# A change to a kernel

A Trainium2 kernel in raw Bass. Each change is traced through the code before it is run; then its result is given, and at the end why.

## The inputs

From the reference program:

~~~python
kernel_name = 'mk_flamingo_gated_d4_seqx_r8_16d327'
~~~

The reference program's inputs, by name, type and shape:

~~~text
x: float32 [4, 512, 128]
ctx_1024: float32 [4, 77, 128]
mask_SxS2_bk0: bool [512, 77]
mask_BxS2_ik0: int32 [4, 77]
mask_BxS2_if1: int32 [4, 77]
g_xattn: float32 [4]
g_ffn: float32 [4]
L0_xattn_Wq: float32 [128, 128]
L0_xattn_bq: float32 [128]
L0_xattn_Wk: float32 [128, 128]
L0_xattn_bk: float32 [128]
L0_xattn_Wv: float32 [128, 128]
L0_xattn_bv: float32 [128]
L0_xattn_Wo: float32 [128, 128]
L0_xattn_bo: float32 [128]
L0_ffn_Win: float32 [128, 64]
L0_ffn_bin_: float32 [64]
L0_ffn_W1: float32 [64, 16]
L0_ffn_b1: float32 [64, 16]
L0_ffn_W2: float32 [64, 16]
L0_ffn_b2: float32 [64]
L0_ffn_Wout: float32 [64, 128]
L0_ffn_bout: float32 [128]
L1_xattn_Wq: float32 [128, 128]
L1_xattn_bq: float32 [128]
L1_xattn_Wk: float32 [128, 128]
L1_xattn_bk: float32 [128]
L1_xattn_Wv: float32 [128, 128]
L1_xattn_bv: float32 [128]
L1_xattn_Wo: float32 [128, 128]
L1_xattn_bo: float32 [128]
L1_xattn_w1: float32 [64, 3]
L1_xattn_b1: float32 [64]
L1_xattn_w2: float32 [64, 64]
L1_xattn_b2: float32 [64]
L1_xattn_w3: float32 [1, 64]
L1_xattn_b3: float32 [1]
L1_ffn_router_w: float32 [128, 4]
L1_ffn_router_b: float32 [4]
L1_ffn_w1: float32 [4, 128, 512]
L1_ffn_w3: float32 [4, 128, 512]
L1_ffn_w2: float32 [4, 512, 128]
L2_xattn_Wq: float32 [128, 128]
L2_xattn_bq: float32 [128]
L2_xattn_Wk: float32 [128, 128]
L2_xattn_bk: float32 [128]
L2_xattn_Wv: float32 [128, 128]
L2_xattn_bv: float32 [128]
L2_xattn_Wo: float32 [128, 128]
L2_xattn_bo: float32 [128]
L2_ffn_gate_w: float32 [8, 128]
L2_ffn_rms_w: float32 [128]
L2_ffn_W1: float32 [8, 352, 128]
L2_ffn_W2: float32 [8, 352, 128]
L2_ffn_W3: float32 [8, 128, 352]
L3_xattn_W: float32 [128, 128]
L3_xattn_diagonal: float32 [128]
L3_ffn_W_experts: float32 [8, 128, 128]
L3_ffn_b_experts: float32 [8, 128]
L3_ffn_W_router: float32 [8, 128]
L3_ffn_b_router: float32 [8]
~~~

## The kernel

This version passes the check below. Parts that the changes do not touch are left out, as marked.

~~~python
import math
from contextlib import ExitStack
import concourse.bass as bass
from concourse import mybir
F32 = mybir.dt.float32
F32R = mybir.dt.float32r
BF16 = mybir.dt.bfloat16
ALU = mybir.AluOpType
ACT = mybir.ActivationFunctionType
AX = mybir.AxisListType
P = 128
T = 4
N = P * T
B = 4
STREAMS = 2
S2 = 77
H = 16
HD = 8
G = 4
J = H // G
ROOT = float(HD) ** -0.5
OFF = float(2.0 ** 100)
PAD = -3.0e38
# ... lines 24 to 28 left out
MOE1 = 4
F1 = 512
MOE2 = 8
# ... lines 32 to 37 stand in the diff
def kind(u):
    return "AF"[(u // STREAMS) % 2] + str(u // STREAMS // 2)
def pieces(width):
    return [(o, min(P, width - o)) for o in range(0, width, P)]
class Signal:
    def __init__(self, sem, seen, counts, name):
        self.sem, self.counts = sem, counts.setdefault(name, {})
        self.seen, self.total = seen.get(name, {}), 0
    def up(self, *key, by=1):
        self.total += by
        self.counts[key] = self.total
        return (self.sem, by)
    def at(self, *key):
        return (self.sem, self.seen[key] if self.seen else 1)
def build(nc, a, out, seen, counts):
    with ExitStack() as ctx:
        sems = []
        def sb(name, shape, dt=F32):
            return ctx.enter_context(nc.sbuf_tensor(name, shape, dt))
        def sig(name):
            s = ctx.enter_context(nc.semaphore(name))
            sems.append(s)
            return Signal(s, seen, counts, name)
# ... lines 61 to 67 stand in the diff
        onesb = sb("onesb", [1, P], BF16)
        minus_half = sb("minus_half", [P, T])
        gates_col = sb("gates_col", [P, 2, LAYERS])
        graw = sb("graw", [P, 2, LAYERS])
        WqR = [sb(f"WqR{l}", [P, G, 4 * 32]) for l in range(3)]
        WkR = [sb(f"WkR{l}", [P, G, 4 * 32]) for l in range(3)]
# ... lines 74 to 76 left out
        bcol = sb("bcol", [P, 3, 2, G])
# ... lines 78 to 92 left out
        m1_w1 = sb("m1_w1", [P, MOE1, F1])
        m1_w3 = sb("m1_w3", [P, MOE1, F1])
        m1_w2 = sb("m1_w2", [P, MOE1, F1 // P, P])
        m2_router = sb("m2_router", [P, MOE2])
        m2_rms = sb("m2_rms", [P, 1])
        m2_w1 = sb("m2_w1", [P, MOE2 * F2])
        m2_w2 = sb("m2_w2", [P, MOE2 * F2])
        m2_w3 = sb("m2_w3", [P, MOE2, 3, P])
# ... lines 101 to 107 stand in the diff
            def tmp(name, shape, dt=F32):
                return pro.enter_context(nc.sbuf_tensor(name, shape, dt))
            nat1 = [tmp(f"nat1{i}", [P, P]) for i in range(3)]
# ... lines 111 to 132 left out
            landed = {n: sig("landed_" + n) for n in ("small", "gates", "turn", "m2", "rest", "mask")}
# ... lines 134 to 162 left out
            def _(sp):
                for l in (0, 2):
                    for n, w in (("Wq", Wq), ("Wk", Wk), ("Wv", Wv), ("Wo", Wo)):
                        sp.dma_start(w[l][:], a[f"L{l}_xattn_{n}"]).then_inc(*landed["small"].up(by=16))
                for l in range(3):
                    for n, row in (("bq", brow[0:1, 0, l, :]), ("bk", brow[0:1, 1, l, :]),
                                   ("bv", rows[0:1, 0, l, :]), ("bo", rows[0:1, 1, l, :])):
                        sp.dma_start(row, a[f"L{l}_xattn_{n}"].rearrange("(o n) -> o n", o=1)) \
                            .then_inc(*landed["small"].up(by=16))
                for src, dst in ((a["L3_xattn_diagonal"], diag), (a["L1_xattn_b1"], t_b1), (a["L1_xattn_b2"], t_b2),
                                 (a["L0_ffn_b2"], f0_b2), (a["L0_ffn_bout"], f0_bout), (a["L2_ffn_rms_w"], m2_rms)):
                    sp.dma_start(dst[:], src.rearrange("(n o) -> n o", o=1)).then_inc(*landed["small"].up(by=16))
                sp.dma_start(t_w3[:], a["L1_xattn_w3"].rearrange("o n -> n o")).then_inc(*landed["small"].up(by=16))
                sp.dma_start(t_b3[:], a["L1_xattn_b3"].partition_broadcast(S2)).then_inc(*landed["small"].up(by=16))
                sp.dma_start(nat_in[:], a["L0_ffn_Win"]).then_inc(*landed["small"].up(by=16))
                sp.dma_start(f0_wout[:], a["L0_ffn_Wout"]).then_inc(*landed["small"].up(by=16))
                for c in range(C0):
                    sp.dma_start(f0_out[:, c, :],
                                 a["L0_ffn_Wout"][c * 8:c * 8 + 8, :].unsqueeze(1).to_broadcast([8, I0, P])) \
                        .then_inc(*landed["small"].up(by=16))
# ... lines 183 to 189 stand in the diff
                    .then_inc(*landed["rest"].up("all", by=16))
                for name in ("small", "rest", "gates"):
                    sp.wait_ge(*landed[name].at("all"))
            @block.scalar
            def _(act):
                act.dma_start(graw[:, 0, :], a["g_xattn"].partition_broadcast(P)).then_inc(*landed["gates"].up(by=16))
                act.dma_start(graw[:, 1, :], a["g_ffn"].partition_broadcast(P)).then_inc(*landed["gates"].up("all", by=16))
                act.dma_start(m8[:], a["mask_SxS2_bk0"].rearrange("(p t) k -> p t k", t=T)) \
                    .then_inc(*landed["mask"].up("all", by=16))
                for i, n in enumerate(("Wq", "Wk", "Wv")):
                    act.dma_start(nat1[i][:], a[f"L1_xattn_{n}"]).then_inc(*landed["turn"].up(by=16))
                act.dma_start(nat3x[:], a["L3_xattn_W"]).then_inc(*landed["turn"].up(by=16))
                act.dma_start(natwo[:], a["L1_xattn_Wo"]).then_inc(*landed["turn"].up(by=16))
                act.dma_start(nat_t1[:], a["L1_xattn_w1"]).then_inc(*landed["turn"].up(by=16))
                act.dma_start(nat_t2[:], a["L1_xattn_w2"]).then_inc(*landed["turn"].up(by=16))
                act.dma_start(nat_r[:, 0, :], a["L2_ffn_gate_w"]).then_inc(*landed["turn"].up(by=16))
                act.dma_start(nat_r[:, 1, :], a["L3_ffn_W_router"]).then_inc(*landed["turn"].up(by=16))
                for i, n in enumerate(("W1", "b1", "W2")):
                    act.dma_start(nat_f0[:, i, :], a[f"L0_ffn_{n}"].rearrange("(c m) i -> c (m i)", c=C0)) \
                        .then_inc(*landed["turn"].up(by=16))
                act.dma_start(nat_bin[:], a["L0_ffn_bin_"].rearrange("(c m) -> c m", c=C0)) \
                    .then_inc(*landed["turn"].up("all", by=16))
                act.dma_start(nat_e[:], a["L3_ffn_W_experts"].rearrange("e o i -> o e i")).then_inc(*landed["m2"].up(by=16))
                act.dma_start(nat_m1[:], a["L2_ffn_W1"].rearrange("e n d -> (e n) d").rearrange("(c p) d -> p c d", p=P)) \
                    .then_inc(*landed["m2"].up(by=16))
                act.dma_start(nat_m2[:], a["L2_ffn_W2"].rearrange("e n d -> (e n) d").rearrange("(c p) d -> p c d", p=P)) \
                    .then_inc(*landed["m2"].up(by=16))
                act.dma_start(nat_m3[:], a["L2_ffn_W3"].rearrange("e m n -> m e n")).then_inc(*landed["m2"].up("all", by=16))
                act.wait_ge(*landed["gates"].at("all"))
# ... lines 219 to 227 left out
            def _(pool):
# ... lines 229 to 232 left out
                pool.memset(onesb[:], 1.0).then_inc(*zeroed.up("all"))
                pool.wait_ge(*zeroed.at("all"))
                pool.affine_select(out=ident[:], in_=ident[:], compare_op=ALU.not_equal, fill=1.0, base=0,
                                   pattern=[[-1, P]], channel_multiplier=1).then_inc(*const.up("ident"))
                pool.affine_select(out=quad_b[:], in_=quad[:], compare_op=ALU.is_ge, fill=0.0, base=0,
                                   pattern=[[-32, 4], [-HD, J]], channel_multiplier=1).then_inc(*const.up("quad_low"))
                pool.wait_ge(*const.at("quad_low"))
                pool.affine_select(out=quad[:], in_=quad_b[:], compare_op=ALU.is_ge, fill=0.0, base=HD - 1,
                                   pattern=[[32, 4], [HD, J]], channel_multiplier=-1).then_inc(*const.up("quad"))
            @block.vector
            def _(dve):
                dve.wait_ge(*zeroed.at("all"))
                dve.wait_ge(*landed["mask"].at("all"))
                dve.tensor_copy(mf[:], m8[:]).then_inc(*folded.up("mask8"))
                dve.wait_ge(*folded.at("mask8"))
                dve.tensor_scalar(mf[:], mf[:], -1.0, OFF, ALU.add, ALU.mult).then_inc(*folded.up("mask"))
                dve.wait_ge(*folded.at("mask"))
                dve.tensor_copy(mask_q[:], mf[:])
                dve.wait_ge(*landed["turn"].at("all"))
                dve.tensor_tensor(nat_f0[:, 3, :].rearrange("c (m i) -> c m i", i=I0),
                                  nat_f0[:, 0, :].rearrange("c (m i) -> c m i", i=I0),
                                  nat_bin[:].unsqueeze(2).to_broadcast([C0, M0 // C0, I0]), ALU.mult) \
                    .then_inc(*folded.up("binw"))
                dve.wait_ge(*folded.at("binw"))
# ... lines 257 to 263 stand in the diff
                    if i % 2 == 0:
                        dve.wait_ge(*turned.at(i))
                        for n, (src, dst, at) in enumerate(row):
                            k, m = src.shape
                            op = dve.tensor_copy(dst, bank[i % 8][0:m, at:at + k])
                        op.then_inc(*keptD.up(i))
                dve.wait_ge(*landed["small"].at("all"))
# ... lines 271 to 284 left out
            def _(pe):
                pe.wait_ge(*const.at("ident"))
                for i, (load, row) in enumerate(groups):
                    pe.wait_ge(*landed[load].at("all"))
# ... lines 289 to 301 left out
                pe.wait_ge(*landed["small"].at("all"))
                for l in range(3):
                    for i in range(2):
                        for g in range(G):
                            c = (l * 2 + i) * G + g
                            for q in range(4):
                                pe.matmul(bank[0][32 * q:32 * q + 32, c:c + 1], brow[0:1, i, l, 32 * g:32 * g + 32],
                                          ones[0:1, 0:1], start=True, stop=True, tile_position=(0, 32 * q))
                pe.matmul(bank[0][:, 24:25], f0_wout[:], f0_b2[:], start=True, stop=True)
                for f in range(3):
                    op = pe.matmul(bank[1][:, f * 64:(f + 1) * 64], ident[0:3, f:f + 1].to_broadcast([3, P]), t_w1T[:], start=True, stop=True)
                op.then_inc(*turned.up("columns"))
# ... lines 314 to 320 stand in the diff
    t_w1b, t_b1, t_b2, t_w2T, t_w3, t_b3 = (v[n] for n in ("t_w1b", "t_b1", "t_b2", "t_w2T", "t_w3", "t_b3"))
    f0_in, f0_out, f0_cols, f0_bias = (v[n] for n in ("f0_in", "f0_out", "f0_cols", "f0_bias"))
# ... lines 323 to 328 stand in the diff
        return [sb(f"{name}{s}", shape, dt) for s in range(STREAMS)]
    x = two("x", [P, T, P])
    ctxn = two("ctxn", [S2, P])
    ctxT = two("ctxT", [P, S2])
    xf = two("xf", [P, N])
# ... lines 334 to 345 stand in the diff
    mr_f = two("mr_f", [1, 2, S2])
    mr = two("mr", [1, 2, S2], BF16)
    ksum = two("ksum", [P, G])
    lg = two("lg", [P, T, LG])
# ... lines 350 to 357 stand in the diff
    xn = sb("xn", [P, T, P])
    Ksp = sb("Ksp", [P, G, S2])
    qsum = sb("qsum", [P, G])
    NPT = 6
    PT = [sb(f"PT{i}", [S2, N]) for i in range(NPT)]
    Os = sb("Os", [P, 2, N])
# ... lines 364 to 374 left out
    pk = sb("pk", [P, G])
# ... lines 376 to 381 left out
     at_s, lps, lg_s, less, ge, gps, gT_s, wbps, xw_s, chk, chkA, chkV, fps, oT_s, ft, x2_s, x3_s, stored) = (
# ... lines 383 to 417 left out
    it = ctx.enter_context(nc.Fori(0, B // STREAMS))
    with nc.Block() as block:
        @block.sync
        def _(sp):
            for s in range(STREAMS):
                sp.dma_start(x[s][:], xv[it, s]).then_inc(*in_x[s].up("all", by=16))
                sp.dma_start(ctxn[s][:], cv[it, s]).then_inc(*in_ctx[s].up("all", by=16))
                for i, m in enumerate((ik, jf)):
                    sp.dma_start(mk_i[s][:, i:i + 1], m[it, s].rearrange("(k o) -> k o", o=1)).then_inc(*in_mask[s].up(i, 0, by=16))
                    sp.dma_start(mr_i[s][:, i, :], m[it, s].rearrange("(o k) -> o k", o=1)).then_inc(*in_mask[s].up(i, 1, by=16))
            for s in range(STREAMS):
                sp.wait_ge(*done_x.at(UNITS - STREAMS + s))
                sp.dma_start(ov[it, s], x[s][:]).then_inc(*stored.up(s, by=16))
            sp.wait_ge(*stored.at(STREAMS - 1))
        @block.gpsimd
        def _(pool):
            def pre(u):
# ... lines 435 to 439 left out
                if k == "F2":
                    pool.wait_ge(*rs_s.at(u))
                    pool.tensor_tensor(rstd[s][:, 2, :], rstd[s][:, 1, :], rstd[s][:, 1, :], ALU.mult).then_inc(*rs_s.up(u, "sq"))
                    pool.wait_ge(*rs_s.at(u, "sq"))
                    pool.tensor_tensor(rstd[s][:, 2, :], rstd[s][:, 2, :], mv[s][:, :, 1], ALU.mult).then_inc(*rs_s.up(u, "ms"))
# ... lines 445 to 448 left out
                for _ in range(steps_pre(k)):
                    yield
# ... lines 451 to 462 stand in the diff
            def pre(u):
                s, k = u % STREAMS, kind(u)
                l = int(k[1])
                def normalized():
                    act.wait_ge(*xT_ps.at(u, T - 1))
                    act.activation(xf[s][:], bank[4][:], ACT.Copy, scale=m2_rms[:, 0:1] if k == "F2" else 1.0) \
                        .then_inc(*xf_s.up(u))
                if k in MHA:
                    if k == "A0":
                        act.wait_ge(*ctx_ps.at(s))
                        act.activation(ctxT[s][:], bank[4][:, 0:S2], ACT.Copy).then_inc(*ctx_t.up(s))
                    yield
                    if u >= 1 and kind(u - 1) == k:
                        act.wait_ge(*kt_s.at(u - 1, J - 1))
                    act.wait_ge(*kps.at(u))
                    for g in range(G):
                        act.activation(Ksp[:, g, :].bitcast(F32R), bank[4][:, g * S2:(g + 1) * S2], ACT.Identity,
                                       bias=bcol[:, l, 1, g:g + 1], accum_out=ksum[s][:, g:g + 1]).then_inc(*ksp.up(u, g))
# ... lines 481 to 485 left out
                    act.wait_ge(*zero_s.at(s))
                    act.activation(VP[s][:, :, 0:HD] if l != 2 else VM[s][:, :, 0:HD],
                                   bank[4][0:S2, 0:P].rearrange("p (h d) -> p h d", d=HD), ACT.Copy,
                                   scale=mk[s][:, 1:2] if l == 2 else 1.0).then_inc(*vp_s.up(u))
# ... lines 490 to 497 stand in the diff
                            act.wait_ge(*esub.at(u, n))
                            act.activation(Eb[:, n % 2, :], Eb[:, n % 2, :], ACT.Exp, scale=ROOT).then_inc(*eexp.up(u, n))
# ... lines 500 to 502 left out
                    if l == 1:
# ... lines 504 to 506 left out
                        act.activation(hid[:, 0, :], bank[0][0:64, 0:H], ACT.Gelu, bias=t_b1[:, 0:1]).then_inc(*tact.up(u, 0))
                        yield
                        act.wait_ge(*tps.at(u, 1))
                        act.activation(hid[:, 1, :], bank[1][0:64, 0:H], ACT.Gelu, bias=t_b2[:, 0:1]).then_inc(*tact.up(u, 1))
                        yield
                        act.wait_ge(*temp.at(u, "clip"))
                        act.activation(invt[:, 1, :], invt[:, 0, :], ACT.Exp, scale=-1.0).then_inc(*tact.up(u, 2))
# ... lines 514 to 520 stand in the diff
                    yield
                    normalized()
                    yield
# ... lines 524 to 527 left out
                    act.activation(x1r[s], bank[0][:], ACT.Relu).then_inc(*qhi.up(u, 0))
# ... lines 529 to 531 left out
                    act.activation(nmT3[s][:], bank[4][0:1, :], ACT.Copy).then_inc(*nmT_s.up(u))
                    yield
                else:
# ... lines 535 to 538 left out
                    if k in router:
                        E = router[k][2]
                        act.wait_ge(*less.at(u))
                        act.activation(gw[s][:, :, 0:E], gw[s][:, :, 0:E], ACT.Exp).then_inc(*ge.up(u))
# ... lines 543 to 549 stand in the diff
                l = int(k[1])
                if k in MHA:
                    def copy_out(g):
# ... lines 553 to 555 left out
                        act.activation(Os[:, g % 2, :], bank[6 + g % 2][:], ACT.Copy).then_inc(*os_s.up(u, g))
                    for h in range(H):
                        act.wait_ge(*st.at(u, h))
                        if h >= NPT:
                            act.wait_ge(*ops.at(u, (h - NPT) // J))
                        if l == 1:
                            act.wait_ge(*temp.at(u, "invt"))
                        act.activation(PT[h % NPT][:], bank[2 + h % 2][0:S2, :], ACT.Exp,
                                       scale=invt[:, 2, h:h + 1] if l == 1 else ROOT,
                                       bias=mk[s][:, 2:3] if l == 2 else 0.0).then_inc(*pt.up(u, h))
# ... lines 566 to 572 left out
                    act.activation(attT[:], bank[6][:], ACT.Copy).then_inc(*at_s.up(u))
# ... lines 574 to 576 left out
                if k == "A3":
                    act.wait_ge(*st.at(u, 0))
                    act.activation(PT[0][:], bank[2][0:S2, :], ACT.Exp, bias=mk[s][:, 3:4]).then_inc(*pt.up(u, 0))
# ... lines 580 to 583 left out
                if k == "F0":
                    for c in range(C0):
# ... lines 586 to 588 left out
                        act.activation(hb[c % 3][:], bank[(2, 3, 6)[c % 3]][:], ACT.Relu, scale=f0_cols[:, 0, c:c + 1],
                                       bias=f0_cols[:, 1, c:c + 1]).then_inc(*chkA.up(u, c))
# ... lines 591 to 610 left out
        def _(dve):
            def pre(u):
                s, k = u % STREAMS, kind(u)
                l = int(k[1])
                def statistics():
                    if u < STREAMS:
                        dve.wait_ge(*in_x[s].at("all"))
# ... lines 618 to 625 left out
                def masks():
# ... lines 627 to 638 left out
                    dve.wait_ge(*zero_s.at(s))
                    dve.tensor_copy(VM[s][:, :, HD:HD + 1], mk[s][:, 1:2].unsqueeze(2).to_broadcast([S2, H, 1])) \
                        .then_inc(*msk.up("all", s))
                def normalize():
# ... lines 643 to 645 left out
                    for t in range(T):
                        dve.tensor_scalar(xn[:, t, :], x[s][:, t, :], mv[s][:, t, 0:1], rstd[s][:, 1, t:t + 1],
                                          ALU.subtract, ALU.mult).then_inc(*xn_s.up(u, t))
                    if k == "F2":
                        for t in range(T):
                            dve.wait_ge(*xn_s.at(u, t))
                            dve.scalar_tensor_tensor(out=x[s][:, t, :], in0=xn[:, t, :], scalar=gates_col[:, 1, 2:3],
                                                     in1=x[s][:, t, :], op0=ALU.mult, op1=ALU.add).then_inc(*xn_s.up(u, t, "x"))
                        dve.wait_ge(*rs_s.at(u, "rms"))
                        for t in range(T):
                            dve.wait_ge(*xn_s.at(u, t, "x"))
                            dve.tensor_scalar(xn[:, t, :], xn[:, t, :], rstd[s][:, 3, t:t + 1], None, ALU.mult) \
# ... lines 658 to 660 left out
                    masks()
                yield
# ... lines 663 to 686 stand in the diff
                        t, g = n // G, n % G
                        dve.wait_ge(*esq.at(u, n))
                        dve.tensor_reduce(Z[:, 0, t, J * g:J * g + J], Eb[:, n % 2, :].rearrange("p (h k) -> p h k", k=S2),
                                          AX.X, ALU.add)
                        dve.tensor_reduce(Z[:, 1, t, J * g:J * g + J], Eq[:, n % 2, :].rearrange("p (h k) -> p h k", k=S2),
                                          AX.X, ALU.add).then_inc(*temp.up(u, "sums", n))
                    for n in range(NS):
# ... lines 694 to 698 left out
                        if l == 1:
                            if n >= 2:
                                sums(n - 2)
                                dve.wait_ge(*temp.at(u, "sums", n - 2))
                            dve.wait_ge(*nm_s.at(u, n))
                            dve.tensor_tensor(Eb[:, n % 2, :].rearrange("p (h k) -> p h k", k=S2), block_ps,
                                              nm[s][:, t, J * g:J * g + J].unsqueeze(2).to_broadcast([P, J, S2]), ALU.add) \
                                .then_inc(*esub.up(u, n))
                        yield
                    if l == 1:
                        sums(NS - 2)
                        sums(NS - 1)
# ... lines 711 to 717 stand in the diff
                        dve.wait_ge(*temp.at(u, "z1"))
                        dve.tensor_tensor(zt[:, 1], zt[:, 1], zt[:, 0], ALU.mult).then_inc(*temp.up(u, "z2"))
                        dve.wait_ge(*temp.at(u, "z2"))
                        dve.tensor_scalar(zt[:, 1], zt[:, 1], 1.0 / S2, None, ALU.subtract).then_inc(*temp.up(u, "z3"))
                        dve.tensor_tensor(feat[:, 0, :].rearrange("p (g j) -> p g j", j=J),
                                          pk[:].unsqueeze(2).to_broadcast([P, G, J]),
                                          quad[:, 0:1, :].to_broadcast([P, G, J]), ALU.mult)
                        dve.wait_ge(*temp.at(u, "z3"))
                        dve.tensor_reduce(feat[:, 2, :], zt[:, 1].rearrange("p t h -> p h t"), AX.X, ALU.add) \
                            .then_inc(*temp.up(u, "feat"))
# ... lines 728 to 731 left out
                        dve.tensor_scalar(invt[:, 0, :], bank[0][0:S2, 0:H], t_b3[:, 0:1], LOG_T_MIN, ALU.add, ALU.max) \
                            .then_inc(*temp.up(u, "low"))
                        dve.wait_ge(*temp.at(u, "low"))
                        dve.tensor_scalar(invt[:, 0, :], invt[:, 0, :], LOG_T_MAX, None, ALU.min).then_inc(*temp.up(u, "clip"))
                        yield
                        dve.wait_ge(*tact.at(u, 2))
                        if u >= 1 and kind(u - 1) == k:
                            dve.wait_ge(*pt.at(u - 1, H - 1))
                        dve.tensor_scalar(invt[:, 2, :], invt[:, 1, :], 0.5, None, ALU.mult).then_inc(*temp.up(u, "invt"))
                        yield
                    yield
                elif k == "A3":
                    yield
                    dve.wait_ge(*x2_s.at(u))
                    dve.tensor_scalar(x2r[s][:, 1, :], x2r[s][:, 0, :], diag[:, 0:1], None, ALU.mult).then_inc(*qlo.up(u, 1))
# ... lines 747 to 753 left out
                else:
                    yield
                    if k in router:
                        E = router[k][2]
                        dve.wait_ge(*lps.at(u))
                        dve.wait_ge(*zero_s.at(s))
                        dve.tensor_copy(lg[s][:, :, 0:E], bank[4][:, 0:T * E].rearrange("p (t e) -> p t e", e=E)) \
                            .then_inc(*lg_s.up(u, "logits"))
                        dve.wait_ge(*lg_s.at(u, "logits"))
                        for t in range(T):
                            dve.max(top[s][:, t, :], lg[s][:, t, :]).then_inc(*lg_s.up(u, "top", t))
                        dve.wait_ge(*lg_s.at(u, "top", T - 1))
                        dve.tensor_tensor(gw[s][:, :, 0:E], lg[s][:, :, 0:E], top[s][:, :, 0:1].to_broadcast([P, T, E]),
                                          ALU.subtract).then_inc(*less.up(u))
                        dve.memset(top[s][:, :, 2:8], PAD).then_inc(*lg_s.up(u, "two"))
                        dve.wait_ge(*lg_s.at(u, "two"))
                        for t in range(T):
                            dve.match_replace(rep[s][:, t, :], in_to_replace=top[s][:, t, :], in_values=lg[s][:, t, :],
                                              imm_value=-PAD).then_inc(*lg_s.up(u, "rep", t))
                        dve.wait_ge(*lg_s.at(u, "rep", T - 1))
                        dve.tensor_tensor(rep[s][:, :, 0:E], rep[s][:, :, 0:E], lg[s][:, :, 0:E], ALU.not_equal) \
                            .then_inc(*lg_s.up(u, "sel"))
                        yield
                        dve.wait_ge(*ge.at(u))
                        dve.wait_ge(*lg_s.at(u, "sel"))
                        if k == "F3":
                            dve.tensor_reduce(gs[s][:, 0, :], gw[s][:, :, 0:E], AX.X, ALU.add).then_inc(*lg_s.up(u, "sum"))
                            dve.wait_ge(*lg_s.at(u, "sum"))
                        dve.tensor_tensor(gw[s][:, :, 0:E], gw[s][:, :, 0:E], rep[s][:, :, 0:E], ALU.mult) \
                            .then_inc(*lg_s.up(u, "kept"))
                        dve.wait_ge(*lg_s.at(u, "kept"))
                        if k != "F3":
                            dve.tensor_reduce(gs[s][:, 0, :], gw[s][:, :, 0:E], AX.X, ALU.add).then_inc(*lg_s.up(u, "sum"))
                            dve.wait_ge(*lg_s.at(u, "sum"))
                        dve.reciprocal(gs[s][:, 1, :], gs[s][:, 0, :]).then_inc(*lg_s.up(u, "inv"))
# ... lines 789 to 794 stand in the diff
            def body(u):
                s, k = u % STREAMS, kind(u)
# ... lines 797 to 803 left out
                if k in MHA:
                    def divide(g):
# ... lines 806 to 811 left out
                        dve.tensor_tensor(att[:, :, 32 * g:32 * g + 32].rearrange("p t (j d) -> p t j d", d=HD),
                                          turned[:, :, :, 0:HD], rden[:, g].unsqueeze(3).to_broadcast([P, T, J, HD]),
                                          ALU.mult).then_inc(*norm.up(u, g))
# ... lines 815 to 825 left out
                if k == "A3":
# ... lines 827 to 830 left out
                    dve.tensor_scalar(gs[s][:, 1, :], gs[s][:, 0, :], gate, None, ALU.mult).then_inc(*x3_s.up(u, "gate"))
# ... lines 832 to 843 left out
                if k in chunks:
                    for n, (e, i, o, m) in enumerate(chunks[k]):
                        if i == 0:
# ... lines 847 to 849 left out
                            dve.tensor_tensor(xw[e % 2][:], xf[s][:], bank[7][:], ALU.mult).then_inc(*xw_s.up(u, e))
                        dve.wait_ge(*chkA.at(u, n))
                        dve.wait_ge(*chk.at(u, n))
                        dve.tensor_tensor(hb[n % 3][0:m, :], hb[n % 3][0:m, :], bank[(2, 3, 6)[(2 * n + 1) % 3]][0:m, :],
                                          ALU.mult).then_inc(*chkV.up(u, n))
                        yield
                if k == "F3":
                    for e in range(MOE3):
# ... lines 858 to 860 left out
                        dve.tensor_tensor(xw[e % 2][:], xf[s][:], bank[(2, 7)[e % 2]][:], ALU.mult).then_inc(*xw_s.up(u, e))
# ... lines 862 to 868 left out
        def _(pe):
            reader = {}
# ... lines 871 to 874 left out
            def pre(u):
                s, k = u % STREAMS, kind(u)
                l = int(k[1])
                def transpose_x():
                    free(4)
                    for t in range(T):
                        pe.wait_ge(*(xn_s.at(u, t, "y") if k == "F2" else xn_s.at(u, t)))
                        pe.transpose(bank[4][:, t * P:(t + 1) * P], xn[:, t, :], ident[:]).then_inc(*xT_ps.up(u, t))
                    reader[4] = (xf_s, u)
                if k in MHA:
                    if k == "A0":
                        pe.wait_ge(*in_ctx[s].at("all"))
                        free(4)
                        pe.transpose(bank[4][:, 0:S2], ctxn[s][:], ident[0:S2, 0:S2]).then_inc(*ctx_ps.up(s))
                        reader[4] = (ctx_t, s)
                    yield
                    free(4)
                    pe.wait_ge(*ctx_t.at(s))
# ... lines 893 to 899 stand in the diff
                    yield
                    free(4)
                    pe.matmul(bank[4][0:S2, 0:P], ctxT[s][:], Wv[l][:], start=True, stop=False)
                    pe.matmul(bank[4][0:S2, 0:P], ones[0:1, 0:S2], rows[0:1, 0, l, :], start=False, stop=True) \
                        .then_inc(*vps.up(u))
                    reader[4] = (vp_s, u)
                    yield
                    pe.wait_ge(*xf_s.at(u))
                    for g in range(G):
                        free(g % 2)
                        pe.matmul(bank[g % 2][:], WqR[l][:, g, :], xf[s][:], start=True, stop=True).then_inc(*qps.up(u, g))
                        reader[g % 2] = (qlo, u, g)
                        yield
                    for n in range(NS):
                        t, g = n // G, n % G
                        free(n % 2)
                        if n == 0:
                            pe.wait_ge(*kt_s.at(u, J - 1))
# ... lines 918 to 925 stand in the diff
                                           start=False, stop=True)
                        if l == 2:
                            pe.wait_ge(*msk.at("all", s))
                            op = pe.matmul(dst, onesb[:], mr[s][0:1, 0:1, :].to_broadcast([1, J, S2]),
                                           start=False, stop=True)
                        op.then_inc(*sps.up(u, n))
                        reader[n % 2] = (esub, u, n) if l == 1 else (nm_s, u, n)
                        yield
                    if l == 1:
                        yield
                        free(0)
                        pe.wait_ge(*temp.at(u, "feat"))
# ... lines 938 to 943 left out
                        pe.matmul(bank[1][0:64, 0:H], t_w2T[:], hid[:, 0, :], start=True, stop=True).then_inc(*tps.up(u, 1))
                        yield
                        pe.wait_ge(*tact.at(u, 1))
                        pe.matmul(bank[0][0:S2, 0:H], t_w3[:, 0:1].to_broadcast([64, S2]), hid[:, 1, :],
                                  start=True, stop=True).then_inc(*tps.up(u, 2))
                        reader[0] = (temp, u, "low")
                        reader[1] = (tact, u, 1)
                        yield
                        yield
                        yield
# ... lines 954 to 962 stand in the diff
                    yield
                    transpose_x()
# ... lines 965 to 967 left out
                    reader[4] = (x2_s, u)
# ... lines 969 to 976 left out
                    pe.wait_ge(*qhi.at(u, 0))
                    for t in range(T):
                        dst = bank[1][:, t * S2:(t + 1) * S2]
# ... lines 980 to 991 left out
                else:
# ... lines 993 to 996 left out
                    if k in router:
                        w, b, E = router[k]
                        free(4)
                        pe.wait_ge(*xf_s.at(u))
                        for t in range(T):
                            dst = bank[4][:, t * E:(t + 1) * E]
                            op = pe.matmul(dst, xf[s][:, t * P:(t + 1) * P], w[:], start=True, stop=b is None)
                            if b is not None:
                                op = pe.matmul(dst, ones[0:1, 0:P], b[:], start=False, stop=True)
                        op.then_inc(*lps.up(u))
                        reader[4] = (lg_s, u, "logits")
                        yield
                        yield
# ... lines 1010 to 1016 stand in the diff
            def body(u):
                s, k = u % STREAMS, kind(u)
# ... lines 1019 to 1025 stand in the diff
                            h = g * J + j
                            pe.wait_ge(*pt.at(u, h))
                            op = pe.matmul(bank[6 + g % 2][32 * j:32 * j + 32, :], vals[:, h, :], PT[h % NPT][:],
                                           start=True, stop=True, tile_position=(0, 32 * j))
                        op.then_inc(*ops.up(u, g))
                        reader[6 + g % 2] = (os_s, u, g)
                    def turn(g):
                        free(6 + g % 2)
                        for t in range(T):
                            op = pe.transpose(bank[6 + g % 2][:, t * P:(t + 1) * P], Os[:, g % 2, t * P:(t + 1) * P], ident[:])
                        op.then_inc(*tops.up(u, g))
# ... lines 1037 to 1048 stand in the diff
                        if h % J == 2 and h > J:
                            turn(h // J - 1)
                        yield
                    weigh(G - 1)
                    yield
                    turn(G - 1)
                    yield
                    free(6)
                    pe.wait_ge(*norm.at(u, G - 1))
# ... lines 1058 to 1064 left out
                    for t in range(T):
                        dst = bank[7][:, t * P:(t + 1) * P]
# ... lines 1067 to 1072 left out
                if k == "A3":
                    free(2)
                    pe.wait_ge(*nmT_s.at(u))
                    pe.matmul(bank[2][0:S2, :], x2r[s][:, 1, :], x1r[s], start=True, stop=False)
                    pe.matmul(bank[2][0:S2, :], ones[0:1, 0:S2], nmT3[s][:], start=False, stop=True).then_inc(*st.up(u, 0))
# ... lines 1078 to 1109 left out
                if k in chunks:
                    todo = chunks[k]
                    E = router[k][2]
# ... lines 1113 to 1119 stand in the diff
                        e, i, o, m = todo[n]
                        if n == 0:
                            free(5)
                        pe.wait_ge(*chkV.at(u, n))
                        wd = m1_w2[0:m, e, i, :] if k == "F1" else m2_w3[0:m, e, i, :]
# ... lines 1125 to 1127 left out
                    for n, (e, i, o, m) in enumerate(todo):
# ... lines 1129 to 1143 left out
                        reader[bg] = (chkV, u, n)
                        yield
                    down(len(todo) - 1)
                    fps.counts[(u, "end")] = fps.counts[(u, len(todo) - 1)]
# ... lines 1148 to 1158 stand in the diff
                            pe.wait_ge(*xw_s.at(u, e - 1))
                            pe.matmul(bank[5][:], m3_w[:, e - 1, :], xw[(e - 1) % 2][:], start=False, stop=False) \
                                .then_inc(*fps.up(u, e - 1))
                        yield
                    pe.wait_ge(*xw_s.at(u, MOE3 - 1))
                    pe.matmul(bank[5][:], m3_w[:, MOE3 - 1, :], xw[(MOE3 - 1) % 2][:], start=False, stop=True) \
                        .then_inc(*fps.up(u, MOE3 - 1))
# ... lines 1166 to 1208 left out
~~~

## The check

Each version is built for the chip and then run in the instruction-level simulator with its race detector on. The run must end, and the outputs must be finite and agree with the reference within bounds. A version can fail by a data race, a semaphore race, a deadlock, NaN or inf, wrong values, a read of memory that it has not written, or a refusal by the build. The simulator fills memory that was never written with NaN and refuses most reads of bytes that still belong to an earlier tile.

## Change 1, to the kernel above

~~~diff
--- before.py
+++ after.py
@@ -32,6 +32,7 @@
 F2 = 352
 MOE3 = 8
 EMAX = 8
+QK = 96
 LG = 16
 M0, I0 = 64, 16
 C0 = M0 * I0 // P
@@ -61,7 +62,8 @@
         bank = [ctx.enter_context(nc.psum_tensor(f"bank{i}", [P, 512], F32)) for i in range(8)]
         ident = sb("ident", [P, P])
         identb = sb("identb", [P, P], BF16)
-        ident_r = sb("ident_r", [H, H], F32R)
+        pick1 = sb("pick1", [2 * MOE1, MOE1], F32R)
+        pick2 = sb("pick2", [2 * MOE2, MOE2], F32R)
         quad = sb("quad", [P, 4, J])
         hmask = sb("hmask", [P, J])
         ones = sb("ones", [P, P])
@@ -101,7 +103,7 @@
         m3_router = sb("m3_router", [P, MOE3])
         m3_rb = sb("m3_rb", [1, MOE3])
         m3_w = sb("m3_w", [P, MOE3, P])
-        m3_b = sb("m3_b", [MOE3, P])
+        m3_b = sb("m3_b", [2 * MOE3, P])
         mask_q = sb("mask_q", [P, T, S2], BF16)
         mask_k = sb("mask_k", [S2, N], BF16)
         with ExitStack() as pro:
@@ -183,7 +185,8 @@
                 sp.dma_start(m1_router[:], a["L1_ffn_router_w"]).then_inc(*landed["small"].up(by=16))
                 sp.dma_start(m1_rb[:], a["L1_ffn_router_b"].rearrange("(o n) -> o n", o=1)).then_inc(*landed["small"].up(by=16))
                 sp.dma_start(m3_rb[:], a["L3_ffn_b_router"].rearrange("(o n) -> o n", o=1)).then_inc(*landed["small"].up(by=16))
-                sp.dma_start(m3_b[:], a["L3_ffn_b_experts"]).then_inc(*landed["small"].up("all", by=16))
+                sp.dma_start(m3_b[0:MOE3, :], a["L3_ffn_b_experts"]).then_inc(*landed["small"].up(by=16))
+                sp.dma_start(m3_b[MOE3:2 * MOE3, :], a["L3_ffn_b_experts"]).then_inc(*landed["small"].up("all", by=16))
                 sp.dma_start(m1_w1[:], a["L1_ffn_w1"].rearrange("e d f -> d e f")).then_inc(*landed["rest"].up(by=16))
                 sp.dma_start(m1_w3[:], a["L1_ffn_w3"].rearrange("e d f -> d e f")).then_inc(*landed["rest"].up(by=16))
                 sp.dma_start(m1_w2[:], a["L1_ffn_w2"].rearrange("e (c p) d -> p e c d", p=P)) \
@@ -257,7 +260,8 @@
                 dve.tensor_tensor(nat_f0[:, 3, :], nat_f0[:, 3, :], nat_f0[:, 1, :], ALU.add).then_inc(*folded.up("b1"))
                 dve.wait_ge(*const.at("ident"))
                 dve.tensor_copy(identb[:], ident[:])
-                dve.tensor_copy(ident_r[:], ident[0:H, 0:H])
+                for pick, e in ((pick1, MOE1), (pick2, MOE2)):
+                    dve.tensor_tensor(pick[:], ident[0:2 * e, 0:e], ident[0:2 * e, e:2 * e], ALU.add)
                 dve.wait_ge(*const.at("quad"))
                 dve.tensor_reduce(hmask[:], quad[:].rearrange("p q j -> p j q"), AX.X, ALU.add)
                 for i, (_, row) in enumerate(groups):
@@ -314,7 +318,7 @@
         main(nc, a, out, dict(locals()))
 def main(nc, a, out, v):
     ctx, sb, sig, bank = v["ctx"], v["sb"], v["sig"], v["bank"]
-    ident, identb, ident_r = v["ident"], v["identb"], v["ident_r"]
+    ident, identb = v["ident"], v["identb"]
     quad, hmask, ones, onesb, minus_half, gates_col = (v[n] for n in (
         "quad", "hmask", "ones", "onesb", "minus_half", "gates_col"))
     WqR, WkR, Wv, Wo, rows, bcol, W3x, diag = (v[n] for n in ("WqR", "WkR", "Wv", "Wo", "rows", "bcol", "W3x", "diag"))
@@ -323,6 +327,7 @@
     mask_q, mask_k = v["mask_q"], v["mask_k"]
     router = {"F1": (v["m1_router"], v["m1_rb"], MOE1), "F2": (v["m2_router"], None, MOE2),
               "F3": (v["m3_router"], v["m3_rb"], MOE3)}
+    pick = {"F1": v["pick1"], "F2": v["pick2"], "F3": v["pick2"]}
     m1_w1, m1_w3, m1_w2, m2_w1, m2_w2, m2_w3, m2_rms, m3_w, m3_b = (v[n] for n in (
         "m1_w1", "m1_w3", "m1_w2", "m2_w1", "m2_w2", "m2_w3", "m2_rms", "m3_w", "m3_b"))
     def two(name, shape, dt=F32):
@@ -334,12 +339,11 @@
     stats = two("stats", [P, T, 6])
     mv = two("mv", [P, T, 2])
     rstd = two("rstd", [P, 4, T])
-    KT = two("KT", [P, H, S2], F32R)
+    KT = two("KT", [QK + H, H, S2], F32R)
     VP = two("VP", [S2, H, 32])
     VM = two("VM", [S2, H, 32])
-    Qs = two("Qs", [P, G, N], F32R)
+    Qs = two("Qs", [QK + H, G, N], F32R)
     nm = two("nm", [P, T, H])
-    nmT = two("nmT", [H, N], F32R)
     mk_i = two("mk_i", [S2, 2], mybir.dt.int32)
     mr_i = two("mr_i", [1, 2, S2], mybir.dt.int32)
     mk = two("mk", [S2, 4])
@@ -350,8 +354,9 @@
     top = two("top", [P, T, 8])
     rep = two("rep", [P, T, LG])
     gw = two("gw", [P, T, EMAX])
+    gp = two("gp", [P, T, 2 * EMAX])
     gs = two("gs", [P, 2, T])
-    gT = two("gT", [EMAX, N])
+    gT = two("gT", [2 * EMAX, N], F32R)
     x2r = two("x2r", [P, 2, S2])
     nm3 = two("nm3", [P, T])
     nmT3 = two("nmT3", [1, N])
@@ -451,12 +456,17 @@
             def body(u):
                 for _ in range(steps_main(kind(u))):
                     yield
+            pool.memset(pk[:], 0.0)
             for s in range(STREAMS):
                 pool.memset(VP[s][:], 0.0)
                 pool.memset(VM[s][:], 0.0).then_inc(*zero_s.up("values", s))
                 pool.wait_ge(*zero_s.at("values", s))
                 pool.memset(VP[s][:, :, HD:HD + 1], 1.0)
-                pool.memset(lg[s][:], PAD).then_inc(*zero_s.up(s))
+                pool.memset(lg[s][:], PAD).then_inc(*zero_s.up("ones", s))
+                pool.wait_ge(*zero_s.at("ones", s))
+                pool.tensor_copy(KT[s][QK:QK + H, :, :], ident[QK:QK + H, QK:QK + H].unsqueeze(2).to_broadcast([H, H, S2])) \
+                    .then_inc(*zero_s.up(s))
+                pool.wait_ge(*zero_s.at(s))
             run(pre, body)
         @block.scalar
         def _(act):
@@ -490,8 +500,8 @@
                     yield
                     for g in range(G):
                         act.wait_ge(*qps.at(u, g))
-                        act.activation(Qs[s][:, g, :], bank[g % 2][:], ACT.Identity, bias=bcol[:, l, 0, g:g + 1],
-                                       accum_out=qsum[:, g:g + 1]).then_inc(*qhi.up(u, g))
+                        act.activation(Qs[s][0:QK, g, :], bank[g % 2][0:QK, :], ACT.Identity, bias=bcol[0:QK, l, 0, g:g + 1],
+                                       accum_out=qsum[0:QK, g:g + 1]).then_inc(*qhi.up(u, g))
                         yield
                     for n in range(NS):
                         if l == 1:
@@ -514,7 +524,8 @@
                         yield
                         yield
                     act.wait_ge(*nmps.at(u))
-                    act.activation(nmT[s][:], bank[4][0:H, :], ACT.Copy).then_inc(*nmT_s.up(u))
+                    for g in range(G):
+                        act.activation(Qs[s][QK:QK + H, g, :], bank[4][QK:QK + H, :], ACT.Copy).then_inc(*nmT_s.up(u, g))
                     yield
                 elif k == "A3":
                     yield
@@ -543,7 +554,7 @@
                         yield
                         yield
                         act.wait_ge(*gps.at(u))
-                        act.activation(gT[s][0:E, :], bank[4][0:E, :], ACT.Copy).then_inc(*gT_s.up(u))
+                        act.activation(gT[s][0:2 * E, :], bank[4][0:2 * E, :], ACT.Copy).then_inc(*gT_s.up(u))
                         yield
             def body(u):
                 s, k = u % STREAMS, kind(u)
@@ -663,24 +674,22 @@
                 normalize()
                 yield
                 if k in MHA:
-                    for q in (1, 3):
-                        for g in range(G):
-                            dve.wait_ge(*ksp.at(u, G - 1))
-                            r = slice(32 * q, 32 * q + 32)
-                            dve.scalar_tensor_tensor(out=Ksp[r, g, :], in0=bank[4][r, g * S2:(g + 1) * S2],
-                                                     scalar=bcol[r, l, 1, g:g + 1], in1=Ksp[r, g, :],
-                                                     op0=ALU.add, op1=ALU.subtract).then_inc(*klo.up(u, q, g))
-                    yield
-                    yield
-                    dve.wait_ge(*klo.at(u, 3, G - 1))
-                    ktv = KT[s][:].rearrange("p (g j) k -> p g j k", j=J)
+                    dve.wait_ge(*ksp.at(u, G - 1))
+                    for g in range(G):
+                        dve.scalar_tensor_tensor(out=Ksp[32:64, g, :], in0=bank[4][32:64, g * S2:(g + 1) * S2],
+                                                 scalar=bcol[32:64, l, 1, g:g + 1], in1=Ksp[32:64, g, :],
+                                                 op0=ALU.add, op1=ALU.subtract).then_inc(*klo.up(u, g))
+                    yield
+                    yield
+                    dve.wait_ge(*klo.at(u, G - 1))
+                    ktv = KT[s][0:QK].rearrange("p (g j) k -> p g j k", j=J)
                     for j in range(J):
-                        dve.tensor_scalar(ktv[:, :, j, :], Ksp[:], hmask[:, j:j + 1], None, ALU.mult).then_inc(*kt_s.up(u, j))
+                        dve.tensor_scalar(ktv[:, :, j, :], Ksp[0:QK], hmask[0:QK, j:j + 1], None, ALU.mult).then_inc(*kt_s.up(u, j))
                     yield
                     for g in range(G):
                         dve.wait_ge(*qhi.at(u, g))
-                        dve.scalar_tensor_tensor(out=Qs[s][64:128, g, :], in0=bank[g % 2][64:128, :],
-                                                 scalar=bcol[64:128, l, 0, g:g + 1], in1=Qs[s][64:128, g, :].bitcast(F32),
+                        dve.scalar_tensor_tensor(out=Qs[s][64:QK, g, :], in0=bank[g % 2][64:QK, :],
+                                                 scalar=bcol[64:QK, l, 0, g:g + 1], in1=Qs[s][64:QK, g, :].bitcast(F32),
                                                  op0=ALU.add, op1=ALU.subtract).then_inc(*qlo.up(u, g))
                         yield
                     def sums(n):
@@ -711,7 +720,7 @@
                         dve.wait_ge(*temp.at(u, "sums", NS - 1))
                         dve.reciprocal(zt[:, 0], Z[:, 0]).then_inc(*temp.up(u, "inv"))
                         dve.tensor_reduce(feat[:, 1, :], nm[s][:].rearrange("p t h -> p h t"), AX.X, ALU.add)
-                        dve.tensor_tensor(pk[:], qsum[:], ksum[s][:], ALU.mult).then_inc(*temp.up(u, "pk"))
+                        dve.tensor_tensor(pk[0:QK], qsum[0:QK], ksum[s][0:QK], ALU.mult).then_inc(*temp.up(u, "pk"))
                         yield
                         dve.wait_ge(*temp.at(u, "inv"))
                         dve.tensor_tensor(zt[:, 1], Z[:, 1], zt[:, 0], ALU.mult).then_inc(*temp.up(u, "z1"))
@@ -789,6 +798,11 @@
                         dve.wait_ge(*lg_s.at(u, "inv"))
                         dve.tensor_tensor(gw[s][:, :, 0:E], gw[s][:, :, 0:E],
                                           gs[s][:, 1, :].unsqueeze(2).to_broadcast([P, T, E]), ALU.mult) \
+                            .then_inc(*lg_s.up(u, "whole"))
+                        dve.wait_ge(*lg_s.at(u, "whole"))
+                        dve.tensor_copy(gp[s][:, :, 0:E].bitcast(F32R), gw[s][:, :, 0:E]).then_inc(*lg_s.up(u, "high"))
+                        dve.wait_ge(*lg_s.at(u, "high"))
+                        dve.tensor_tensor(gp[s][:, :, E:2 * E], gw[s][:, :, 0:E], gp[s][:, :, 0:E], ALU.subtract) \
                             .then_inc(*lg_s.up(u, "gates"))
                         yield
                         yield
@@ -893,7 +907,7 @@
                     for g in range(G):
                         op = pe.matmul(bank[4][:, g * S2:(g + 1) * S2], WkR[l][:, g, :], ctxT[s][:], start=True, stop=True)
                     op.then_inc(*kps.up(u))
-                    reader[4] = (klo, u, 3, G - 1)
+                    reader[4] = (klo, u, G - 1)
                     yield
                     yield
                     transpose_x()
@@ -918,8 +932,8 @@
                         if n < G:
                             pe.wait_ge(*qlo.at(u, g))
                         dst = bank[n % 2][:, 0:J * S2]
-                        op = pe.matmul(dst, Qs[s][:, g, t * P:(t + 1) * P],
-                                       KT[s][:, J * g:J * g + J, :].rearrange("p h k -> p (h k)"),
+                        op = pe.matmul(dst, Qs[s][0:QK, g, t * P:(t + 1) * P],
+                                       KT[s][0:QK, J * g:J * g + J, :].rearrange("p h k -> p (h k)"),
                                        start=True, stop=l == 1)
                         if l == 0:
                             op = pe.matmul(dst, identb[:], mask_q[:, t:t + 1, :].to_broadcast([P, J, S2]),
@@ -954,9 +968,10 @@
                     pe.wait_ge(*nm_s.at(u, NS - 1))
                     free(4)
                     for t in range(T):
-                        op = pe.transpose(bank[4][0:H, t * P:(t + 1) * P], nm[s][:, t, :], ident[:])
+                        op = pe.matmul(bank[4][QK:QK + H, t * P:(t + 1) * P], nm[s][:, t, :], ident[:],
+                                       start=True, stop=True, tile_position=(0, QK))
                     op.then_inc(*nmps.up(u))
-                    reader[4] = (nmT_s, u)
+                    reader[4] = (nmT_s, u, G - 1)
                     yield
                 elif k == "A3":
                     yield
@@ -1010,7 +1025,7 @@
                         free(4)
                         pe.wait_ge(*lg_s.at(u, "gates"))
                         for t in range(T):
-                            op = pe.transpose(bank[4][0:E, t * P:(t + 1) * P], gw[s][:, t, 0:E], ident[:])
+                            op = pe.transpose(bank[4][0:2 * E, t * P:(t + 1) * P], gp[s][:, t, 0:2 * E], ident[:])
                         op.then_inc(*gps.up(u))
                         reader[4] = (gT_s, u)
                         yield
@@ -1019,7 +1034,6 @@
                 l = int(k[1])
                 if k in MHA:
                     vals = VM[s] if l == 2 else VP[s]
-                    pe.wait_ge(*nmT_s.at(u))
                     def weigh(g):
                         free(6 + g % 2)
                         for j in range(J):
@@ -1037,12 +1051,13 @@
                         reader[6 + g % 2] = (norm, u, g)
                     for h in range(H):
                         free(2 + h % 2)
+                        if h == 0:
+                            pe.wait_ge(*zero_s.at(s))
                         dst = bank[2 + h % 2][0:S2, :]
-                        pe.matmul(dst, KT[s][:, h, :], Qs[s][:, h // J, :], start=True, stop=False)
                         if l == 0:
-                            pe.matmul(dst, identb[0:S2, 0:S2], mask_k[:], start=False, stop=False)
-                        pe.matmul(dst, ident_r[:, h:h + 1].to_broadcast([H, S2]), nmT[s][:], start=False, stop=True) \
-                            .then_inc(*st.up(u, h))
+                            pe.matmul(dst, identb[0:S2, 0:S2], mask_k[:], start=True, stop=False)
+                        pe.wait_ge(*nmT_s.at(u, h // J))
+                        pe.matmul(dst, KT[s][:, h, :], Qs[s][:, h // J, :], start=l != 0, stop=True).then_inc(*st.up(u, h))
                         reader[2 + h % 2] = (pt, u, h)
                         if h % J == 0 and h:
                             weigh(h // J - 1)
@@ -1113,7 +1128,7 @@
                     pe.wait_ge(*gT_s.at(u))
                     def broadcast(e):
                         free(7)
-                        pe.matmul(bank[7][:], ident[0:E, e:e + 1].to_broadcast([E, P]), gT[s][0:E, :], start=True, stop=True) \
+                        pe.matmul(bank[7][:], pick[k][:, e:e + 1].to_broadcast([2 * E, P]), gT[s][0:2 * E, :], start=True, stop=True) \
                             .then_inc(*wbps.up(u, e))
                         reader[7] = (xw_s, u, e)
                     def down(n):
@@ -1148,11 +1163,11 @@
                 if k == "F3":
                     pe.wait_ge(*gT_s.at(u))
                     free(5)
-                    pe.matmul(bank[5][:], m3_b[:], gT[s][:], start=True, stop=False)
+                    pe.matmul(bank[5][:], m3_b[:], gT[s][:].bitcast(F32), start=True, stop=False)
                     for e in range(MOE3):
                         b = (2, 7)[e % 2]
                         free(b)
-                        pe.matmul(bank[b][:], ident[0:MOE3, e:e + 1].to_broadcast([MOE3, P]), gT[s][:], start=True, stop=True) \
+                        pe.matmul(bank[b][:], pick[k][:, e:e + 1].to_broadcast([2 * MOE3, P]), gT[s][:], start=True, stop=True) \
                             .then_inc(*wbps.up(u, e))
                         reader[b] = (xw_s, u, e)
                         if e:
~~~

### Trace

1. The diff, hunk by hunk.
 - `QK = 96`. `ident_r` goes; `pick1` [8,4] and `pick2` [16,8], F32R, arrive.
 - `m3_b` becomes [16,128], loaded by two DMAs on `landed["small"]`.
 - The prologue DVE writes the picks by `tensor_tensor`.
 - `KT` and `Qs` shrink to 112 partitions, `nmT` goes, `gp` [P,T,16] arrives, `gT` becomes [16,N] F32R.
 - Pool: `pk` memset, a copy of identity into `KT` rows 96:112, new `zero_s` keys.
 - ACT: `Qs` rows 0:96, then four copies of bank 4 rows 96:112 on `nmT_s(u,g)`; `gT` takes 2E rows.
 - DVE: `klo(u,g)`, 96-row operands, `gp` high/low with `lg_s` keys "whole" and "high".
 - PE: reader of bank 4, 96-row scores, `nm` by a matmul at column tile 96, a reordered S^T group, gates through `pick`.

2. Picks. `pick = ident[0:2e,0:e] + ident[0:2e,e:2e]`. For e=4, row 1 column 1 is 1+0 and row 5 column 1 is 0+1. Column c therefore selects rows c and c+e. Both inputs start at partition 0, after `const.at("ident")`. The copies have no increment of their own, but the queue is strict FIFO and later DVE increments follow before `main` starts. `v["pick1"]` and `v["pick2"]` are locals of `build`. `dict(locals())` no longer needs `ident_r`, and the printed users of it are gone.

3. `m3_b`. Rows 0:8 and 8:16 get the same [8,128] source. "all" now sits on the later DMA, so its count covers both. In F3, `m3_b[:]` is [16,128] against `gT[s][:].bitcast(F32)` [16,512], giving b·hi + b·lo. E=8, so all 16 rows of `gT` are written for that unit.

4. Quadrants. Does dropping partitions 96:128 lose a needed term? Quadrants are 0: Khi·Qhi, 1: Klo·Qhi, 2: Khi·Qlo, 3: Klo·Qlo. The last is a product of two rounding remainders, so the result barely moves. DVE makes lo in `Ksp[32:64]` and `Qs[64:96]`; starts 32 and 64 with 32 partitions stay within one quadrant. Each `scalar_tensor_tensor` has one PSUM tensor input and one SBUF tensor input.

5. `klo`. For g=0..3 the keys are (u,0)..(u,3). DVE waits for `klo.at(u, G - 1)` before `KT`, and PE's reader of bank 4 uses that key. ACT's reads of bank 4 precede, since DVE waits for `ksp.at(u, G - 1)`. The number of yields in the hunk is unchanged, so the interleave holds.

6. `pk`. DVE writes 0:96 and reads all 128 partitions. Are 96:128 written first? Pool's `memset(pk)` precedes the increments of `zero_s`. A later Pool instruction's completion needs all eight cores, and each core does its share in order. DVE's `masks()` waits on `zero_s.at(s)`; its calling condition is partly unprinted, but the router code also waits for it, in F1 before A2, while the first `pk` use is in A1. `masks()` must run for `mk`/`VM`, and the printed tail `masks()` sits in `statistics`/`normalize` code of the early units. The rows are multiplied by `quad[:, 0:1, :]`, which is zero outside partitions 0:32, so any finite value serves there, zeros included. `qsum[0:QK]` is exactly what ACT wrote.

7. `KT` rows 96:112. Output [16,16,77]; input `ident[96:112, 96:112].unsqueeze(2)` broadcast to [16,16,77]. Row 96+r of head h is 1 only for r=h. The output dtype is F32R, so the producer rounds. `zero_s` counts: values0=1, ones0=2, key 0=3, values1=4, ones1=5, key 1=6. PE waits for `zero_s.at(s)` at h=0 of each MHA body. DVE writes only 0:96, so nothing overwrites the one-hot rows. Input and output both sit in one Pool core's partitions, 96:112.

8. `nm` into rows 96:112. lhsT `nm[s][:, t, :]` is [128,16], rhs `ident` [128,128], output [16,128] at partition 96, tile position (0,96). The output's start partition fixes the column tile, so 96 agrees, and K=128 uses row tile 0. The skill's "TensorE: Matmul & The Clock Gate" page asks exactly this match. Four `start=True` matmuls clear written bits, not data, and use disjoint columns. ACT waits for `nmps.at(u)` and reads bank 4 rows 96:112, all written. `reader[4] = (nmT_s, u, G - 1)` covers the fourth copy.

9. S^T group, h=0, l=0. `mask_k` matmul has `start=True` over [77,512], then `KT·Qs` with `start=False`, K=112, same region: it accumulates. For l=1,2 `start=l != 0` is True on the only matmul. Waits: `nmT_s.at(u, h // J)`; h=5 needs g=1, h=15 needs g=3, matching `Qs[s][:, h // J, :]`. `Qs` lo and `KT` 0:96 were waited for by PE in `pre` (`qlo`, `kt_s`). Could order change a fully masked row? −2^100 then +2^100 gives 0, as it did when QK was added first. Other heads' terms are 0·2^100 = 0, finite.

10. Reuse of `Qs`. Stream s is rewritten in `pre(u+2)`, after ACT has waited for every `st.at(u,h)`, which is PE's completion of the last reads. `nmT_s` for A3 keeps the single key `(u)`, and A3's body waits for it.

11. Gates. `gw` complete ("whole"), high = F32R rounding into `gp[0:E]`, waited, low = `gw - gp` into E:2E, "gates". PE waits for "gates", transposes [128,2E] to [2E,128] in bank 4, and ACT rounds to F32R: high unchanged, low nearly so. `pick` adds high + low. For F1 rows 0:8 of `gT` are written and read. Rewriting `gp` in a later unit follows DVE's waits on that unit's gate broadcasts, which come after the transposes on PE.

12. `x1r[s]`. ACT writes it from `bank[0][:]`, 128 partitions, and A3's matmul pairs it with 128-row `x2r`. It is an access pattern whose definition lies in left-out lines. Were it a view of `Qs`, 112 rows would not match; the printed lines do not show that, and a view of `Os` [P,2,N] would fit equally.

13. Weighing. No printed line fails. The riskiest new access is the 112-row read of `KT` and `Qs`, closed by `pe.wait_ge(*zero_s.at(s))` and `pe.wait_ge(*nmT_s.at(u, h // J))`. The remaining doubt is the unseen definition of `x1r`, which would be a build refusal. The forecast is that the version should pass.

Verdict before the run: it passes the check (chance of passing: 76 in 100).

### Result

The version passed the check.

## Why change 1 passed

A near version failed with a data race:

~~~text
RaceCondition: Serialization hazard (Pool instruction with Q7 core 0 writing SBUF partitions 96-111 then Pool instruction with Q7 core 6 writing SBUF partitions 96-111): the earlier instruction is Pool instruction #17 and engine Pool is only synchronized with Pool instructions through #15 when the current instruction issues; two Q7 cores both reading, or both writing, the same 16 SBUF partitions at the same time can corrupt data and hang the Pool engine (seen on trn2 hardware). Make the Pool engine wait for the earlier instruction's completion before it issues the current one.
Earlier instruction:
[cut]
~~~

From that version to this one:

~~~diff
--- before.py
+++ after.py
@@ -457,4 +457,5 @@
                 for _ in range(steps_main(kind(u))):
                     yield
+            pool.memset(pk[:], 0.0)
             for s in range(STREAMS):
                 pool.memset(VP[s][:], 0.0)
@@ -462,6 +463,9 @@
                 pool.wait_ge(*zero_s.at("values", s))
                 pool.memset(VP[s][:, :, HD:HD + 1], 1.0)
-                pool.tensor_copy(KT[s][QK:QK + H, :, :], ident[QK:QK + H, QK:QK + H].unsqueeze(2).to_broadcast([H, H, S2]))
-                pool.memset(lg[s][:], PAD).then_inc(*zero_s.up(s))
+                pool.memset(lg[s][:], PAD).then_inc(*zero_s.up("ones", s))
+                pool.wait_ge(*zero_s.at("ones", s))
+                pool.tensor_copy(KT[s][QK:QK + H, :, :], ident[QK:QK + H, QK:QK + H].unsqueeze(2).to_broadcast([H, H, S2])) \
+                    .then_inc(*zero_s.up(s))
+                pool.wait_ge(*zero_s.at(s))
             run(pre, body)
         @block.scalar
@@ -717,5 +721,5 @@
                         dve.reciprocal(zt[:, 0], Z[:, 0]).then_inc(*temp.up(u, "inv"))
                         dve.tensor_reduce(feat[:, 1, :], nm[s][:].rearrange("p t h -> p h t"), AX.X, ALU.add)
-                        dve.tensor_tensor(pk[:], qsum[:], ksum[s][:], ALU.mult).then_inc(*temp.up(u, "pk"))
+                        dve.tensor_tensor(pk[0:QK], qsum[0:QK], ksum[s][0:QK], ALU.mult).then_inc(*temp.up(u, "pk"))
                         yield
                         dve.wait_ge(*temp.at(u, "inv"))
@@ -1048,4 +1052,6 @@
                     for h in range(H):
                         free(2 + h % 2)
+                        if h == 0:
+                            pe.wait_ge(*zero_s.at(s))
                         dst = bank[2 + h % 2][0:S2, :]
                         if l == 0:
~~~

The place most easily broken is the new Pool copy into `KT[s][QK:QK + H, :, :]`. Its operands start at partition 96 and cover 16 partitions. Cores are counted from the operand's start, so core 0 handles partitions 96-111. `pool.memset(lg[s][:], PAD)` starts at 0 and covers 128 partitions, so core 6 handles 96-111.

The near version issued the copy directly before that memset, with no wait between them. Its message names core 0 writing 96-111, then core 6 writing 96-111. The earlier instruction is #17, and Pool is synchronized only through #15. The message does not print the lines, but this pair fits it in order and in cores. The two instructions write different buffers, so the hazard lies in the shared partitions, not in shared bytes.

The passing version puts `lg` first and lets it count on `zero_s.up("ones", s)`. `pool.wait_ge(*zero_s.at("ones", s))` keeps core 6 finished before core 0 starts on those partitions. After the copy, `pool.wait_ge(*zero_s.at(s))` does the same for whatever Pool issues next.

The rule on two cores comes from the message. The GPSIMD page of the Trainium skill supports the need for a wait: consecutive Pool instructions are no barrier between cores. No run of a version with only one of these two waits is shown.

On a chip. No chip run of this version is shown, and a pass in the simulator leaves that open.

The trace in hindsight. The forecast was right, but the main risk was never weighed. Step 7 recounted `zero_s` correctly (1, 2, 3, then 4, 5, 6) and listed the keys, yet gave the two new Pool waits no purpose.

Step 7's "Input and output both sit in one Pool core's partitions, 96:112" holds within the copy, but misleads if read as a fixed ownership: no core owns that range in every instruction. It is core 0 in the copy and core 6 in the `lg` memset.

Step 6 rested partly on the left-out condition of the `masks()` call; the order is also given by `act.wait_ge(*zero_s.at(s))` ahead of the `qhi` increments that DVE awaits. Step 10 assumed the left-out order of `run`, and it is false that `Qs` of stream s is rewritten in `pre(u+2)`: by `kind`, unit u+2 is an F unit, so the next printed writes to `Qs[s]` come in `pre(u+4)` at the earliest, which leaves more room and does not hurt the conclusion. Step 12 rested on the unseen `x1r`; the pass settles that its shape builds.

To carry over. When a Pool instruction on operands that start above partition 0 is added, count its cores from that start and compare with the Pool instructions before and after it: where different cores touch the same 16 partitions, even in different buffers, find the Pool wait on completion between them.
